# Row-at-a-time gathers on the sync queue: longer register loads, a respaced schedule, and a two-slot landing buffer

A Trainium2 kernel in raw Bass, reviewed for correctness before it was run.

## The reference

~~~python
import numpy as np
import jax
import jax.numpy as jnp
def _softmax(x, axis=-1):
    return jax.nn.softmax(x, axis=axis)
def _gelu(x):
    return jax.nn.gelu(x, approximate=True)
def _silu(x):
    return jax.nn.silu(x)
def _sigmoid(x):
    return jax.nn.sigmoid(x)
def _layernorm(x, axis=-1, eps=1e-05):
    m = jnp.mean(x, axis=axis, keepdims=True)
    v = jnp.var(x, axis=axis, keepdims=True)
    return (x - m) / jnp.sqrt(v + eps)
def _scatter_add(tgt, idx, src, axis=0):
    return tgt.at[idx].add(src)
def _segment_sum(src, seg, n):
    return jax.ops.segment_sum(src, seg, n)
kernel_name = 'mk_dlrm_tower_d1_rec_r8_786a94'
def setup_inputs(seed: int=0):
    np.random.seed(seed)
    _w = jnp.asarray
    def _rec_inputs():
        import jax
        import jax.numpy as jnp
        _tk = jax.random.key(seed)
        dense_ctx = jax.random.normal(jax.random.fold_in(_tk, 190), (2048, 16), jnp.float32)
        ids = jnp.stack([jax.random.randint(jax.random.fold_in(_tk, 200 + f), (2048,), 0, v, jnp.int32) for f, v in enumerate([12500, 12500, 125000, 12500, 1000, 1250, 1250, 12500, 1250, 12500, 1250, 1250, 12500, 1000, 1250, 12500, 1250, 12500, 1000, 1000, 1250, 1000, 1000, 1000, 1250, 1250, 1250])], axis=1)
        tbl_0 = 0.05 * jax.random.normal(jax.random.fold_in(_tk, 500 + 0), (12500, 128), jnp.float32)
        tbl_1 = 0.05 * jax.random.normal(jax.random.fold_in(_tk, 500 + 1), (12500, 128), jnp.float32)
        tbl_2 = 0.05 * jax.random.normal(jax.random.fold_in(_tk, 500 + 2), (125000, 128), jnp.float32)
        tbl_3 = 0.05 * jax.random.normal(jax.random.fold_in(_tk, 500 + 3), (12500, 128), jnp.float32)
        tbl_4 = 0.05 * jax.random.normal(jax.random.fold_in(_tk, 500 + 4), (1000, 128), jnp.float32)
        tbl_5 = 0.05 * jax.random.normal(jax.random.fold_in(_tk, 500 + 5), (1250, 128), jnp.float32)
        tbl_6 = 0.05 * jax.random.normal(jax.random.fold_in(_tk, 500 + 6), (1250, 128), jnp.float32)
        tbl_7 = 0.05 * jax.random.normal(jax.random.fold_in(_tk, 500 + 7), (12500, 128), jnp.float32)
        tbl_8 = 0.05 * jax.random.normal(jax.random.fold_in(_tk, 500 + 8), (1250, 128), jnp.float32)
        tbl_9 = 0.05 * jax.random.normal(jax.random.fold_in(_tk, 500 + 9), (12500, 128), jnp.float32)
        tbl_10 = 0.05 * jax.random.normal(jax.random.fold_in(_tk, 500 + 10), (1250, 128), jnp.float32)
        tbl_11 = 0.05 * jax.random.normal(jax.random.fold_in(_tk, 500 + 11), (1250, 128), jnp.float32)
        tbl_12 = 0.05 * jax.random.normal(jax.random.fold_in(_tk, 500 + 12), (12500, 128), jnp.float32)
        tbl_13 = 0.05 * jax.random.normal(jax.random.fold_in(_tk, 500 + 13), (1000, 128), jnp.float32)
        tbl_14 = 0.05 * jax.random.normal(jax.random.fold_in(_tk, 500 + 14), (1250, 128), jnp.float32)
        tbl_15 = 0.05 * jax.random.normal(jax.random.fold_in(_tk, 500 + 15), (12500, 128), jnp.float32)
        tbl_16 = 0.05 * jax.random.normal(jax.random.fold_in(_tk, 500 + 16), (1250, 128), jnp.float32)
        tbl_17 = 0.05 * jax.random.normal(jax.random.fold_in(_tk, 500 + 17), (12500, 128), jnp.float32)
        tbl_18 = 0.05 * jax.random.normal(jax.random.fold_in(_tk, 500 + 18), (1000, 128), jnp.float32)
        tbl_19 = 0.05 * jax.random.normal(jax.random.fold_in(_tk, 500 + 19), (1000, 128), jnp.float32)
        tbl_20 = 0.05 * jax.random.normal(jax.random.fold_in(_tk, 500 + 20), (1250, 128), jnp.float32)
        tbl_21 = 0.05 * jax.random.normal(jax.random.fold_in(_tk, 500 + 21), (1000, 128), jnp.float32)
        tbl_22 = 0.05 * jax.random.normal(jax.random.fold_in(_tk, 500 + 22), (1000, 128), jnp.float32)
        tbl_23 = 0.05 * jax.random.normal(jax.random.fold_in(_tk, 500 + 23), (1000, 128), jnp.float32)
        tbl_24 = 0.05 * jax.random.normal(jax.random.fold_in(_tk, 500 + 24), (1250, 128), jnp.float32)
        tbl_25 = 0.05 * jax.random.normal(jax.random.fold_in(_tk, 500 + 25), (1250, 128), jnp.float32)
        tbl_26 = 0.05 * jax.random.normal(jax.random.fold_in(_tk, 500 + 26), (1250, 128), jnp.float32)
        _rk = jax.random.fold_in(_tk, 7)
        W_top1 = 0.0521996 * jax.random.normal(jax.random.fold_in(_tk, 801), (367, 512), jnp.float32)
        W_top2 = 0.0441942 * jax.random.normal(jax.random.fold_in(_tk, 802), (512, 256), jnp.float32)
        W_top3 = 0.0625 * jax.random.normal(jax.random.fold_in(_tk, 803), (256, 1), jnp.float32)
        b_top1 = jnp.zeros((512,), jnp.float32)
        b_top2 = jnp.zeros((256,), jnp.float32)
        return (dense_ctx, ids, tbl_0, tbl_1, tbl_2, tbl_3, tbl_4, tbl_5, tbl_6, tbl_7, tbl_8, tbl_9, tbl_10, tbl_11, tbl_12, tbl_13, tbl_14, tbl_15, tbl_16, tbl_17, tbl_18, tbl_19, tbl_20, tbl_21, tbl_22, tbl_23, tbl_24, tbl_25, tbl_26, W_top1, b_top1, W_top2, b_top2, W_top3)
    dense_ctx, ids, tbl_0, tbl_1, tbl_2, tbl_3, tbl_4, tbl_5, tbl_6, tbl_7, tbl_8, tbl_9, tbl_10, tbl_11, tbl_12, tbl_13, tbl_14, tbl_15, tbl_16, tbl_17, tbl_18, tbl_19, tbl_20, tbl_21, tbl_22, tbl_23, tbl_24, tbl_25, tbl_26, W_top1, b_top1, W_top2, b_top2, W_top3 = _rec_inputs()
    def _L0_rec_setup():
        import jax, jax.numpy as jnp
        import numpy as np
        def _tri_indices(num_feas):
            return np.array([i * num_feas + j for j in range(1, num_feas) for i in range(j)], dtype=np.int32)
        key = jax.random.key(seed)
        batch, num_feas, embed_dim = (2048, 27, 128)
        inputs = jax.random.normal(key, (batch, num_feas, embed_dim), dtype=jnp.float32)
        return {'inputs': inputs, 'num_feas': num_feas}
    _L0_rec_all = _L0_rec_setup()
    _L0_rec_in = {k: v for k, v in _L0_rec_all.items() if k in ()}
    del _L0_rec_all
    return {'dense_ctx': dense_ctx, 'ids': ids, 'tbl_0': tbl_0, 'tbl_1': tbl_1, 'tbl_2': tbl_2, 'tbl_3': tbl_3, 'tbl_4': tbl_4, 'tbl_5': tbl_5, 'tbl_6': tbl_6, 'tbl_7': tbl_7, 'tbl_8': tbl_8, 'tbl_9': tbl_9, 'tbl_10': tbl_10, 'tbl_11': tbl_11, 'tbl_12': tbl_12, 'tbl_13': tbl_13, 'tbl_14': tbl_14, 'tbl_15': tbl_15, 'tbl_16': tbl_16, 'tbl_17': tbl_17, 'tbl_18': tbl_18, 'tbl_19': tbl_19, 'tbl_20': tbl_20, 'tbl_21': tbl_21, 'tbl_22': tbl_22, 'tbl_23': tbl_23, 'tbl_24': tbl_24, 'tbl_25': tbl_25, 'tbl_26': tbl_26, 'W_top1': W_top1, 'b_top1': b_top1, 'W_top2': W_top2, 'b_top2': b_top2, 'W_top3': W_top3}
def reference(dense_ctx, ids, tbl_0, tbl_1, tbl_2, tbl_3, tbl_4, tbl_5, tbl_6, tbl_7, tbl_8, tbl_9, tbl_10, tbl_11, tbl_12, tbl_13, tbl_14, tbl_15, tbl_16, tbl_17, tbl_18, tbl_19, tbl_20, tbl_21, tbl_22, tbl_23, tbl_24, tbl_25, tbl_26, W_top1, b_top1, W_top2, b_top2, W_top3):
    import jax
    import jax.numpy as jnp
    def _L0_rec_ref(inputs, num_feas):
        import jax, jax.numpy as jnp
        import numpy as np
        def _tri_indices(num_feas):
            return np.array([i * num_feas + j for j in range(1, num_feas) for i in range(j)], dtype=np.int32)
        dot = jnp.einsum('bnd,bmd->bnm', inputs, inputs)
        idx = jnp.asarray(_tri_indices(num_feas))
        flat = dot.reshape(inputs.shape[0], num_feas * num_feas)
        return flat[:, idx]
    e = jnp.stack([tbl_0[ids[:, 0]], tbl_1[ids[:, 1]], tbl_2[ids[:, 2]], tbl_3[ids[:, 3]], tbl_4[ids[:, 4]], tbl_5[ids[:, 5]], tbl_6[ids[:, 6]], tbl_7[ids[:, 7]], tbl_8[ids[:, 8]], tbl_9[ids[:, 9]], tbl_10[ids[:, 10]], tbl_11[ids[:, 11]], tbl_12[ids[:, 12]], tbl_13[ids[:, 13]], tbl_14[ids[:, 14]], tbl_15[ids[:, 15]], tbl_16[ids[:, 16]], tbl_17[ids[:, 17]], tbl_18[ids[:, 18]], tbl_19[ids[:, 19]], tbl_20[ids[:, 20]], tbl_21[ids[:, 21]], tbl_22[ids[:, 22]], tbl_23[ids[:, 23]], tbl_24[ids[:, 24]], tbl_25[ids[:, 25]], tbl_26[ids[:, 26]]], axis=1)
    z = _L0_rec_ref(e, 27)
    z = z.reshape(z.shape[0], -1)
    h = jnp.concatenate([z, dense_ctx], axis=1)
    h = jnp.maximum(h @ W_top1 + b_top1, 0.0)
    h = jnp.maximum(h @ W_top2 + b_top2, 0.0)
    y = h @ W_top3
    return y
_drawn_inputs = setup_inputs
def setup_inputs(seed=0):
    import zlib
    import numpy as np
    out = dict(_drawn_inputs(seed))
    spreads = {'b_top1': (0.0, 0.1), 'b_top2': (0.0, 0.1)}
    factors = {}
    for name, (base, spread) in spreads.items():
        noise = np.random.default_rng([zlib.crc32(name.encode()), seed]).standard_normal(out[name].shape)
        drawn = base * np.exp(spread * noise) if base else spread * noise
        out[name] = jnp.asarray(drawn.astype(out[name].dtype))
    for name, factor in factors.items():
        out[name] = (out[name] * factor).astype(out[name].dtype)
    return out
~~~

## The kernel before

This version passed the check below.

~~~python
from contextlib import ExitStack
import concourse.bass as bass
from concourse import mybir
P = 128
F32 = mybir.dt.float32
F32R = mybir.dt.float32r
I32 = mybir.dt.int32
ALU = mybir.AluOpType
ACT = mybir.ActivationFunctionType
ONE_HOT = (4, 13, 18, 19, 21, 22, 23, 5, 6, 8)
READ_IN_HALF = (7, 10, 10, 10, 10, 10, 10, 10)
ROWS = 125
BY_ROW = (5, 10, 15)
STRETCH = 8
def feature_order(feats):
    return [f for f in range(feats) if f not in ONE_HOT] + list(ONE_HOT[::-1])
def by_row_feature(feats):
    return feature_order(feats)[feats - max(READ_IN_HALF) - 1]
def chunking(feats):
    half = (feats - 1) // 2
    per_chunk = -(-feats // 3)
    return half, per_chunk
def w1_rows(feats, dense):
    half, per_chunk = chunking(feats)
    order = feature_order(feats)
    pairs = feats * (feats - 1) // 2
    rows = []
    for i in range(feats):
        rows.append(pairs + i if i < dense else -2 if i == dense else -1)
        for k in range(1, half + 1):
            a, b = sorted((order[i], order[(i + k) % feats]))
            rows.append(b * (b - 1) // 2 + a)
    return rows
def dlrm_tower(nc, dense, idx_rows, ids_hot, tables, w1, w2, b2, w3, y):
    T, FEATS = idx_rows.shape[1:]
    D = tables[0].shape[1]
    DENSE = dense.shape[2]
    KR, KC, H1 = w1.shape
    H2 = w2.shape[1]
    C1 = H1 // P
    TILE = P
    HALF, PER_CHUNK = chunking(FEATS)
    assert D == P and FEATS == 2 * HALF + 1 and KC * PER_CHUNK == FEATS and KR == PER_CHUNK * (HALF + 1)
    O = len(ONE_HOT)
    GATHERED = feature_order(FEATS)
    GF = FEATS - max(READ_IN_HALF)
    QUAD = 4
    QUADS = -(-GF // QUAD)
    assert QUADS == -(-(FEATS - min(READ_IN_HALF)) // QUAD) and READ_IN_HALF[1:] == (O,) * (T // 2 - 1)
    assert READ_IN_HALF[0] + KC >= O
    EB = 2
    HT = 2
    HALVES = T // HT
    HN = HT * TILE
    TB = 2 * HT
    PITCH = FEATS
    CH = [tables[f].shape[0] // ROWS for f in ONE_HOT]
    KINDS = sorted(set(CH))
    AT = [sum(CH[:o]) for o in range(O + 1)]
    GROUP = 2
    GROUPS = [c // GROUP for c in CH]
    SLOTS = 6
    LOOK = 1
    IDS = 6
    BANKS = 3
    J = 4
    GROUPS32 = TILE // J
    PER_BANK = GROUPS32 // 2
    WRAP = HALF
    FROWS = FEATS + WRAP
    assert all(tables[f].shape[0] == ROWS * c and c % GROUP == 0 for f, c in zip(ONE_HOT, CH))
    assert SLOTS >= LOOK * max(GROUPS)
    SPLIT = 112
    RAW = max(CH) * D
    RAWS = HT * TILE * PITCH // RAW
    WHOLE = RAWS
    assert len(READ_IN_HALF) == HALVES
    def hots_of(h):
        return range(READ_IN_HALF[h])
    def slot(o):
        return FEATS - 1 - o
    def quad(t, q):
        return range(q * QUAD, min(FEATS - len(hots_of(t // HT)), (q + 1) * QUAD))
    def gathers(t, q):
        return [s for s in quad(t, q) if not (t in BY_ROW and s == GF - 1)]
    def rows_landed(t, q):
        return sum(len(gathers(s, q)) for s in range(t % EB, t + 1, EB))
    def plan(t):
        h, odd = divmod(t + 1, HT)
        odd = 1 - odd
        hots = []
        if t == 0:
            hots = HOT0
        elif h < HALVES:
            both = hots_of(h)
            hots = [("hot", h, o) for o in (both[:len(both) // 2] if odd else both[len(both) // 2:])]
        dots = []
        if t > 0:
            dots = [[("dots", t - 1, 0, GROUPS32 // 2)], [], [("dots", t - 1, GROUPS32 // 2, GROUPS32)]]
        after = [[] for _ in range(QUADS)]
        if t > 1:
            after[0].append(("flat", t - 2))
        if t > 2 and odd:
            after[1].append(("layer1", t - 3))
            after[2].append(("layer1", t - 2))
        elif t > 2:
            after[1].append(("layer2", t - 4))
            after[2].append(("layer2", t - 3))
        if t == T - 1:
            return [("flat", t - 2), *dots[0], ("layer1", t - 3), ("quad", t, 0), *dots[2], ("layer1", t - 2),
                    ("quad", t, 1), ("layer2", t - 3), ("quad", t, 2), ("ring", t - 1), ("flat", t - 1),
                    ("layer2", t - 2), ("quad", t, 3), ("layer1", t - 1), ("quad", t, 4)]
        out = []
        for q in range(QUADS):
            mine = hots[len(hots) * q // QUADS:len(hots) * (q + 1) // QUADS]
            if t == 0:
                out += hots[len(hots) * (q + 1) // (QUADS + 1) if q else 0:len(hots) * (q + 2) // (QUADS + 1)]
            out.append(("quad", t, q))
            out += dots[q] if q < len(dots) else []
            out += after[q]
            if t > 0:
                out += mine
        if 0 < t < T - 1:
            out.append(("ring", t - 1))
        return out
    HOT0 = [("hot", 0, o) for o in hots_of(0)]
    END = [("dots", T - 1, 0, GROUPS32 // 2), ("layer2", T - 2), ("dots", T - 1, GROUPS32 // 2, GROUPS32), ("ring", T - 1), ("flat", T - 1), ("layer1", T - 1),
           ("layer2", T - 1)]
    ORDER = [step for t in range(T) for step in plan(t)] + END
    USE = {step: u for u, step in enumerate(step for step in ORDER if step[0] in ("quad", "hot"))}
    TURNED = {step: i + 1 for i, step in enumerate(s for s in USE if s[0] == "quad")}
    HOTS = [step for step in USE if step[0] == "hot"]
    BEFORE = [0]
    for _, _, o in HOTS:
        BEFORE.append(BEFORE[-1] + GROUPS[o])
    READ = {step: n for n, step in enumerate(HOTS)}
    EARLY = len(HOT0) + IDS
    SHARED = WHOLE + 2
    SPLIT_AT = {len(HOT0) + at: WHOLE + i for i, at in enumerate((0, 1, 2, 4, 6))}
    STRETCHES = TILE // STRETCH
    def due(n):
        done = []
        for i, t in enumerate(BY_ROW):
            last = min(len(HOT0) + O * (t + 1) // HT - O // HT, len(HOTS) + 1)
            done += [i * STRETCHES + m for m in range(STRETCHES) if last - STRETCHES + m == n]
        return done
    FIRST = [min(h for _, h, q in HOTS if q == o) for o in range(O)]
    ctx = ExitStack()
    with ctx:
        def sb(name, shape, dt=F32):
            return ctx.enter_context(nc.sbuf_tensor(name, shape, dt))
        def ps(name, shape):
            return ctx.enter_context(nc.psum_tensor(name, shape, F32))
        def sem(name):
            return ctx.enter_context(nc.semaphore(name))
        idx = sb("idx", [P, T, FEATS], I32)
        dense_sb = sb("dense_sb", [P, T, DENSE])
        emb = sb("emb", [P, EB, GF, D])
        tbl = sb("tbl", [P, 2, AT[O], D], F32R)
        ids = sb("ids", [P, IDS, HN], I32)
        one_hot = sb("one_hot", [P, SLOTS, GROUP, HN], F32R)
        row_i = sb("row_i", [P, len(KINDS), max(CH)], I32)
        row_of = sb("row_of", [P, len(KINDS), max(CH)])
        embT = sb("embT", [P, TB, TILE, PITCH])
        flat = sb("flat", [P, FROWS, 32])
        pairs = sb("pairs", [P, 2, FEATS, HALF + 1])
        flatT = sb("flatT", [P, KC, HT * TILE])
        h1T = sb("h1T", [P, C1, HT * TILE])
        h2 = sb("h2", [P, H2])
        y_sb = sb("y_sb", [P, T])
        w1_sb = sb("w1_sb", [P, KC, H1])
        w2_sb = sb("w2_sb", [P, C1, H2])
        w3_sb = sb("w3_sb", [P, H2])
        b2_sb = sb("b2_sb", [P, H2])
        ident = sb("ident", [P, P])
        one_by_one = sb("one_by_one", [P, D])
        embT_feats = embT[:, :, :, :].rearrange("p t c f -> p t f c")
        raw_space = embT[:, HT:TB, :, :].rearrange("p t c f -> p (t c f)")
        def gathered_row(t, s):
            if t in BY_ROW and s == GF - 1:
                return one_by_one[:, :]
            if s >= GF:
                return flatT[:, s - GF, t * D:(t + 1) * D]
            return emb[:, t % EB, s, :]
        def raw(o, a, b):
            if o >= WHOLE:
                home = (h1T, w2_sb, w1_sb, w1_sb, w1_sb)[o - WHOLE]
                return home[a:b, :, :].rearrange("p i j -> p (i j)")[:, 0:CH[o] * D]
            return raw_space[a:b, o * RAW:o * RAW + CH[o] * D]
        embT_ps = [ps(f"embT_ps{i}", [P, 512]) for i in range(BANKS)]
        gram_ps = ps("gram_ps", [P, 2, 512])
        flat_ps = ps("flat_ps", [P, 512])
        h1_ps = ps("h1_ps", [P, 512])
        h2_ps = ps("h2_ps", [P, H2])
        def by_column(c0, c1):
            view = gram_ps[:, :, 0:PER_BANK * FEATS].rearrange("p b (g c) -> p c b g", c=FEATS)
            return view[:, c0:c1, :, :]
        def ring():
            whole = flat[:, :, :]
            return bass.AP(whole.tensor, whole.offset + 32, [list(whole.ap[0]), [33, FEATS], [32, HALF]])
        ident_zeroed = sem("ident_zeroed")
        ident_ready = sem("ident_ready")
        rows_numbered = sem("rows_numbered")
        rows_ready = sem("rows_ready")
        gram_zeroed = sem("gram_zeroed")
        idx_first = sem("idx_first")
        idx_rest = sem("idx_rest")
        staged = [sem(f"staged{o}") for o in range(O)]
        high_ready = sem("high_ready")
        low_ready = sem("low_ready")
        ids_loaded = [sem(f"ids_loaded{b}") for b in range(IDS)]
        hot_built = sem("hot_built")
        hot_used = sem("hot_used")
        weights_loaded = sem("weights_loaded")
        dense_loaded = sem("dense_loaded")
        gathered = [[sem(f"gathered{b}_{q}") for q in range(QUADS)] for b in range(EB)]
        row_landed = sem("row_landed")
        turned = sem("turned")
        embT_ready = sem("embT_ready")
        dotted = sem("dotted")
        flat_filled = sem("flat_filled")
        dense_placed = sem("dense_placed")
        pairs_ready = sem("pairs_ready")
        flat_turned = sem("flat_turned")
        flatT_ready = sem("flatT_ready")
        h1_summed = sem("h1_summed")
        h1_ready = sem("h1_ready")
        h2_summed = sem("h2_summed")
        h2_ready = sem("h2_ready")
        y_ready = sem("y_ready")
        y_turned = sem("y_turned")
        y_in_rows = sem("y_in_rows")
        y_stored = sem("y_stored")
        WEIGHTS = 16 * 4
        block = ctx.enter_context(nc.Block())
        def halves_of(t):
            return t if t >= T - HT else t // HT * HT + HT - 1
        @block.sync
        def _(sp):
            def load_ids(n):
                _, h, o = HOTS[n]
                if n >= IDS:
                    sp.wait_ge(hot_built, BEFORE[n - IDS + 1])
                src = ids_hot[o:o + 1, h * HN:(h + 1) * HN].to_broadcast([P, HN])
                sp.dma_start(ids[:, n % IDS, :], src).then_inc(ids_loaded[n % IDS], 16)
            def load_table(o):
                if o > SHARED:
                    sp.wait_ge(low_ready, o)
                rows = tables[ONE_HOT[o]].rearrange("(p c) d -> p (c d)", p=ROWS)
                for a, b in ((0, SPLIT), (SPLIT, ROWS)):
                    sp.dma_start(raw(o, a, b), rows[a:b, :]).then_inc(staged[o], 16)
            row_ids = [sp.alloc_register(f"row_id{i}") for i in range(STRETCH)]
            f_row = by_row_feature(FEATS)
            def read_rows(m):
                n, r = divmod(m * STRETCH, TILE)
                t = BY_ROW[n]
                if n > 0 and r == 0:
                    sp.wait_ge(turned, TURNED["quad", BY_ROW[n - 1], QUADS - 1])
                sp.load(row_ids, ids_hot[O:O + 1, t * TILE + r:t * TILE + r + STRETCH])
                for i in range(STRETCH):
                    row = sp.snap(row_ids[i], min_val=0, max_val=tables[f_row].shape[0] - 1)
                    sp.dma_start(one_by_one[r + i:r + i + 1, :],
                                 tables[f_row][bass.ds(row, 1), :]).then_inc(row_landed, 16)
            sp.dma_start(idx[:, 0, :], idx_rows[:, 0, :]).then_inc(idx_first, 16)
            for o in range(SHARED + 1):
                load_table(o)
                if o < len(HOT0):
                    load_ids(o)
                if o == 2:
                    sp.dma_start(idx[:, 1:T, :], idx_rows[:, 1:T, :]).then_inc(idx_rest, 16)
            for n in range(len(HOT0), EARLY):
                load_ids(n)
            sp.dma_start(dense_sb[:, :, :], dense).then_inc(dense_loaded, 16)
            for n in range(EARLY, len(HOTS)):
                load_ids(n)
                if n == EARLY:
                    load_table(SHARED + 1)
                elif n == EARLY + 2:
                    load_table(SHARED + 2)
                    sp.wait_ge(hot_used, BEFORE[len(HOT0)])
                    sp.dma_start(w2_sb[:, :, :], w2.rearrange("(k p) n -> p k n", p=P)).then_inc(weights_loaded, 16)
                elif n == EARLY + 5:
                    sp.wait_ge(low_ready, O)
                    sp.dma_start(w1_sb[0:KR, :, :], w1).then_inc(weights_loaded, 16)
                    sp.dma_start(w3_sb[:, :], w3.to_broadcast([P, H2])).then_inc(weights_loaded, 16)
                    sp.dma_start(b2_sb[:, :], b2.to_broadcast([P, H2])).then_inc(weights_loaded, 16)
                for m in due(n):
                    read_rows(m)
            for m in due(len(HOTS)):
                read_rows(m)
            sp.wait_ge(y_in_rows, 1)
            sp.dma_start(y.rearrange("(t c) o -> t (c o)", c=TILE), h2[0:T, 0:TILE]).then_inc(y_stored, 16)
            sp.wait_ge(y_stored, 16)
        @block.gpsimd
        def _(pool):
            pool.memset(ident[:, :], 0.0).then_inc(ident_zeroed, 1)
            pool.wait_ge(ident_zeroed, 1)
            pool.affine_select(out=ident[:, :], in_=ident[:, :], compare_op=ALU.not_equal, fill=1.0, base=0,
                               pattern=[[-1, P]], channel_multiplier=1).then_inc(ident_ready, 1)
            for i, c in enumerate(KINDS):
                pool.iota(row_i[:, i, 0:c], pattern=[[1, c]], base=0, channel_multiplier=c).then_inc(rows_numbered, 1)
            for t in range(T):
                if t == 0:
                    pool.wait_ge(idx_first, 16)
                elif t == 1:
                    pool.wait_ge(idx_rest, 16)
                for q in range(QUADS):
                    if t >= EB and gathers(t, q):
                        pool.wait_ge(turned, TURNED["quad", t - EB, q])
                    for s in gathers(t, q):
                        f = GATHERED[s]
                        pool.indirect_dma_start(
                            gathered_row(t, s), None, tables[f][:, :],
                            bass.IndirectOffsetOnAxis(ap=idx[:, t, f:f + 1], axis=0),
                        ).then_inc(gathered[t % EB][q], 16)
        @block.tensor
        def _(pe):
            def bank_of(step):
                u = USE[step]
                if u >= BANKS:
                    pe.wait_ge(embT_ready, u - BANKS + 1)
                return embT_ps[u % BANKS]
            def read_table(h, o):
                out = bank_of(("hot", h, o))
                whole = h == 0 and o >= WHOLE
                if whole:
                    pe.wait_ge(staged[o], 32)
                elif h == FIRST[o] or h == 1 and o >= WHOLE:
                    pe.wait_ge(low_ready, o + 1)
                for i in range(GROUPS[o]):
                    k = BEFORE[READ["hot", h, o]] + i
                    pe.wait_ge(hot_built, k + 1)
                    for c in range(GROUP):
                        chunk = i * GROUP + c
                        if whole:
                            mm = pe.matmul(out[:, 0:HN], raw(o, 0, ROWS)[:, chunk * D:(chunk + 1) * D],
                                           one_hot[0:ROWS, k % SLOTS, c, :].bitcast(F32),
                                           start=(chunk == 0), stop=(chunk == CH[o] - 1))
                            continue
                        for part in range(2):
                            mm = pe.matmul(out[:, 0:HN], tbl[0:ROWS, part, AT[o] + chunk, :],
                                           one_hot[0:ROWS, k % SLOTS, c, :],
                                           start=(chunk == 0 and part == 0),
                                           stop=(chunk == CH[o] - 1 and part == 1))
                    mm.then_inc(hot_used, 1)
            def turn(t, q):
                if gathers(t, q):
                    pe.wait_ge(gathered[t % EB][q], 16 * rows_landed(t, q))
                if len(gathers(t, q)) < len(quad(t, q)):
                    pe.wait_ge(row_landed, 16 * TILE * (BY_ROW.index(t) + 1))
                out = bank_of(("quad", t, q))
                for i, s in enumerate(quad(t, q)):
                    mm = pe.transpose(out[:, i * P:(i + 1) * P], gathered_row(t, s), ident[:, :])
                mm.then_inc(turned, 1)
            def dots(t, first, end):
                if first == 0:
                    uses = [USE["quad", t, QUADS - 1], USE["hot", t // HT, hots_of(t // HT)[-1]]]
                    pe.wait_ge(embT_ready, max(uses) + 1)
                    if t == 0:
                        pe.wait_ge(gram_zeroed, 1)
                    else:
                        pe.wait_ge(flat_filled, 2 * t)
                for g in range(first, end):
                    b, at = divmod(g, PER_BANK)
                    for j in range(J):
                        rows = embT[:, t % TB, j * GROUPS32 + g, 0:FEATS]
                        mm = pe.matmul(gram_ps[32 * j:32 * j + FEATS, b, at * FEATS:(at + 1) * FEATS], rows, rows,
                                       start=True, stop=True)
                if end == GROUPS32:
                    mm.then_inc(dotted, 1)
            def turn_flat(t):
                pe.wait_ge(pairs_ready, t + 1)
                pe.wait_ge(dense_placed, t + 1)
                if t > 0:
                    pe.wait_ge(flatT_ready, t)
                rows = pairs[:, t % 2, :, :].rearrange("p i n -> p (i n)")
                for k in range(KC):
                    mm = pe.transpose(flat_ps[0:KR, k * TILE:(k + 1) * TILE], rows[:, k * KR:(k + 1) * KR], ident[:, :])
                mm.then_inc(flat_turned, 1)
            def layer1(n):
                alone = n >= T - HT
                pe.wait_ge(flatT_ready, n + 1 if alone else n // HT * HT + HT)
                if n == 0:
                    pe.wait_ge(weights_loaded, WEIGHTS)
                else:
                    pe.wait_ge(h1_ready, n)
                width = TILE if alone else HT * TILE
                x = flatT[0:KR, :, n % HT * TILE:(n % HT + 1) * TILE] if alone else flatT[0:KR, :, :]
                first, count = (0, C1) if alone else (n % HT * C1 // HT, C1 // HT)
                for i in range(count):
                    c = first + i
                    for k in range(KC):
                        mm = pe.matmul(h1_ps[:, i * width:(i + 1) * width], w1_sb[0:KR, k, c * P:(c + 1) * P],
                                       x[:, k, :], start=(k == 0), stop=(k == KC - 1))
                mm.then_inc(h1_summed, 1)
            def last_layer1():
                pe.wait_ge(flatT_ready, T)
                pe.wait_ge(h1_ready, T - 1)
                for c in range(C1):
                    out = (h1_ps, flat_ps)[c // 2]
                    for k in range(KC):
                        mm = pe.matmul(out[:, c % 2 * TILE:(c % 2 + 1) * TILE], w1_sb[0:KR, k, c * P:(c + 1) * P],
                                       flatT[0:KR, k, (T - 1) % HT * TILE:((T - 1) % HT + 1) * TILE],
                                       start=(k == 0), stop=(k == KC - 1))
                    if c % 2:
                        mm.then_inc(h1_summed, 1)
            def layer2(t):
                pe.wait_ge(h1_ready, halves_of(t) + 1)
                if t > 0:
                    pe.wait_ge(h2_ready, t)
                for k in range(C1):
                    if t == T - 1 and k == C1 // 2:
                        pe.wait_ge(h1_ready, T + 1)
                    mm = pe.matmul(h2_ps[:, :], h1T[:, k, t % HT * TILE:(t % HT + 1) * TILE], w2_sb[:, k, :],
                                   start=(k == 0), stop=(k == C1 - 1))
                mm.then_inc(h2_summed, 1)
            pe.wait_ge(ident_ready, 1)
            for kind, *of in ORDER:
                if kind == "quad":
                    turn(*of)
                elif kind == "hot":
                    read_table(*of)
                elif kind == "dots":
                    dots(*of)
                elif kind == "flat":
                    turn_flat(*of)
                elif kind == "layer1" and of[0] == T - 1:
                    last_layer1()
                elif kind == "layer1":
                    layer1(*of)
                elif kind == "layer2":
                    layer2(*of)
            pe.wait_ge(y_ready, T)
            pe.transpose(flat_ps[0:T, 0:TILE], y_sb[:, :], ident[:, :]).then_inc(y_turned, 1)
        @block.vector
        def _(dve):
            def split_low(o):
                dve.wait_ge(high_ready, o + 1)
                dve.tensor_tensor(tbl[0:ROWS, 1, AT[o]:AT[o + 1], :],
                                  raw(o, 0, ROWS).rearrange("p (c d) -> p c d", d=D),
                                  tbl[0:ROWS, 0, AT[o]:AT[o + 1], :].bitcast(F32),
                                  ALU.subtract).then_inc(low_ready, 1)
            def build(n):
                _, _, o = HOTS[n]
                of = ids[0:ROWS, n % IDS, :]
                dve.wait_ge(ids_loaded[n % IDS], 16 * (n // IDS + 1))
                for i in range(GROUPS[o]):
                    k = BEFORE[n] + i
                    if k >= SLOTS:
                        dve.wait_ge(hot_used, k - SLOTS + 1)
                    for c in range(GROUP):
                        chunk = i * GROUP + c
                        done = dve.tensor_scalar(one_hot[0:ROWS, k % SLOTS, c, :], of,
                                                 row_of[0:ROWS, KINDS.index(CH[o]), chunk:chunk + 1], None,
                                                 ALU.is_equal)
                    done.then_inc(hot_built, 1)
            def place_dense(t):
                if t == 0:
                    dve.wait_ge(dense_loaded, 16)
                if t >= 2:
                    dve.wait_ge(flat_turned, t - 1)
                dve.tensor_copy(pairs[:, t % 2, 0:DENSE, 0], dense_sb[:, t, :]).then_inc(dense_placed, 1)
            def layer3(t):
                dve.wait_ge(h2_summed, t + 1)
                if t == 0:
                    dve.wait_ge(weights_loaded, WEIGHTS)
                else:
                    dve.wait_ge(y_ready, t)
                dve.tensor_tensor(h2[:, :], h2_ps[:, :], b2_sb[:, :], ALU.add).then_inc(h2_ready, 1)
                dve.wait_ge(h2_ready, t + 1)
                dve.scalar_tensor_tensor(h2[:, :], h2[:, :], 0.0, w3_sb[:, :], ALU.max, ALU.mult,
                                         accum_out=y_sb[:, t:t + 1]).then_inc(y_ready, 1)
            def fill_flat(t):
                dve.wait_ge(dotted, t + 1)
                if t > 0:
                    dve.wait_ge(pairs_ready, t)
                dve.transpose(flat[:, 0:FEATS, :], by_column(0, FEATS)).then_inc(flat_filled, 1)
                dve.transpose(flat[:, FEATS:FROWS, :], by_column(0, WRAP)).then_inc(flat_filled, 1)
            dve.memset(pairs[:, :, DENSE + 1:FEATS, 0], 0.0)
            dve.memset(pairs[:, :, DENSE:DENSE + 1, 0], 1.0)
            dve.memset(gram_ps[:, :, :], 0.0).then_inc(gram_zeroed, 1)
            dve.wait_ge(rows_numbered, len(KINDS))
            for i, c in enumerate(KINDS):
                dve.tensor_copy(row_of[:, i, 0:c], row_i[:, i, 0:c]).then_inc(rows_ready, 1)
            dve.wait_ge(rows_ready, len(KINDS))
            for o in range(len(HOT0)):
                if o < WHOLE:
                    split_low(o)
                build(o)
            for kind, *of in ORDER:
                if kind == "hot" and READ["hot", of[0], of[1]] in SPLIT_AT:
                    split_low(SPLIT_AT[READ["hot", of[0], of[1]]])
                if kind == "hot" and READ["hot", of[0], of[1]] + LOOK >= len(HOT0):
                    n = READ["hot", of[0], of[1]] + LOOK
                    if n < len(HOTS):
                        build(n)
                elif kind == "dots" and of[2] == GROUPS32:
                    fill_flat(of[0])
                    place_dense(of[0])
                elif kind == "layer2":
                    layer3(*of)
            dve.wait_ge(y_turned, 1)
            dve.tensor_copy(h2[0:T, 0:TILE], flat_ps[0:T, 0:TILE]).then_inc(y_in_rows, 1)
        @block.scalar
        def _(act):
            def split_high(o):
                act.wait_ge(staged[o], 32)
                act.copy(tbl[0:ROWS, 0, AT[o]:AT[o + 1], :],
                         raw(o, 0, ROWS).rearrange("p (c d) -> p c d", d=D)).then_inc(high_ready, 1)
            def copy_hot(h, o):
                n = READ["hot", h, o]
                if h == 1:
                    act.wait_ge(low_ready, WHOLE)
                elif h > 1:
                    act.wait_ge(dotted, HT * (h - 1))
                act.wait_ge(hot_used, BEFORE[n + 1])
                at = h % 2 * HT
                act.copy(embT_feats[:, at:at + HT, slot(o), :],
                         embT_ps[USE["hot", h, o] % BANKS][:, 0:HN].rearrange("p (t c) -> p t c", t=HT),
                         ).then_inc(embT_ready, 1)
            def copy_quad(t, q):
                s = quad(t, q)
                n = len(s)
                act.wait_ge(turned, TURNED["quad", t, q])
                act.copy(embT_feats[:, t % TB, s[0]:s[0] + n, :],
                         embT_ps[USE["quad", t, q] % BANKS][:, 0:n * P].rearrange("p (f c) -> p f c", f=n),
                         ).then_inc(embT_ready, 1)
            def copy_ring(t):
                act.wait_ge(flat_filled, 2 * (t + 1))
                if t >= 2:
                    act.wait_ge(flat_turned, t - 1)
                act.copy(pairs[:, t % 2, :, 1:HALF + 1], ring()).then_inc(pairs_ready, 1)
            def copy_flat(t):
                act.wait_ge(flat_turned, t + 1)
                act.copy(flatT[0:KR, :, t % HT * TILE:(t % HT + 1) * TILE],
                         flat_ps[0:KR, 0:KC * TILE].rearrange("p (k c) -> p k c", k=KC)).then_inc(flatT_ready, 1)
            def relu1(n):
                act.wait_ge(h1_summed, n + 1)
                if n == T - 1:
                    at = n % HT * TILE
                    half = C1 // 2
                    act.activation(h1T[:, 0:half, at:at + TILE],
                                   h1_ps[:, 0:half * TILE].rearrange("p (k c) -> p k c", k=half),
                                   ACT.Relu).then_inc(h1_ready, 1)
                    act.wait_ge(h1_summed, n + 2)
                    act.activation(h1T[:, half:C1, at:at + TILE],
                                   flat_ps[:, 0:half * TILE].rearrange("p (k c) -> p k c", k=half),
                                   ACT.Relu).then_inc(h1_ready, 1)
                elif n >= T - HT:
                    act.activation(h1T[:, :, n % HT * TILE:(n % HT + 1) * TILE],
                                   h1_ps[:, :].rearrange("p (k c) -> p k c", k=C1), ACT.Relu).then_inc(h1_ready, 1)
                else:
                    first = n % HT * C1 // HT
                    act.activation(h1T[:, first:first + C1 // HT, :],
                                   h1_ps[:, :].rearrange("p (k c) -> p k c", k=C1 // HT),
                                   ACT.Relu).then_inc(h1_ready, 1)
            AHEAD = 3
            for o in range(AHEAD):
                split_high(o)
            for kind, *of in ORDER:
                if kind == "hot":
                    n = READ["hot", of[0], of[1]]
                    if n + AHEAD < WHOLE:
                        split_high(n + AHEAD)
                    elif n in SPLIT_AT:
                        split_high(SPLIT_AT[n])
                if kind == "quad":
                    copy_quad(*of)
                elif kind == "hot":
                    copy_hot(*of)
                elif kind == "ring":
                    copy_ring(*of)
                elif kind == "flat":
                    copy_flat(*of)
                elif kind == "layer1":
                    relu1(*of)
def kernel(**inputs):
    import numpy as np
    import concourse.bacc as bacc
    from concourse.bass_utils import run_bass_kernel_spmd
    arrays = {name: np.ascontiguousarray(a) for name, a in inputs.items()}
    batch, feats = arrays["ids"].shape
    ids, dense = arrays.pop("ids"), arrays.pop("dense_ctx")
    arrays["idx_rows"] = np.ascontiguousarray(ids.reshape(-1, P, feats).transpose(1, 0, 2))
    arrays["ids_hot"] = np.ascontiguousarray(ids.T[[*ONE_HOT, by_row_feature(feats)]])
    arrays["dense_rows"] = np.ascontiguousarray(dense.reshape(-1, P, dense.shape[1]).transpose(1, 0, 2))
    w1, b1 = arrays.pop("W_top1"), arrays.pop("b_top1")
    rows = np.concatenate([w1, np.zeros_like(b1)[None], b1[None]])
    half, per_chunk = chunking(feats)
    order = [len(w1) if r == -1 else len(w1) + 1 if r == -2 else r for r in w1_rows(feats, dense.shape[1])]
    arrays["W1_ring"] = np.ascontiguousarray(
        rows[order].reshape(-1, per_chunk * (half + 1), w1.shape[1]).transpose(1, 0, 2))
    for name in ("b_top2", "W_top3"):
        arrays[name] = arrays[name].reshape(1, -1)
    nc = bacc.Bacc("TRN2", target_bir_lowering=False, num_devices=1)
    ap = {name: nc.dram_tensor(f"in_{name}", a.shape, mybir.dt.from_np(a.dtype), kind="ExternalInput").ap()
          for name, a in arrays.items()}
    y = nc.dram_tensor("out_y", (batch, 1), F32, kind="ExternalOutput").ap()
    dlrm_tower(nc, ap["dense_rows"], ap["idx_rows"], ap["ids_hot"], [ap[f"tbl_{f}"] for f in range(feats)],
               ap["W1_ring"], ap["W_top2"], ap["b_top2"], ap["W_top3"], y)
    r = run_bass_kernel_spmd(nc, [{f"in_{name}": a for name, a in arrays.items()}], core_ids=[0])
    return r.results[0]["out_y"]
~~~

## The change

Three batch tiles (5, 10 and 15) fetch one feature's rows by register-addressed DMAs from the sync queue instead of indirect DMAs from GpSimd. The change loads 32 row ids per register load instead of 8, so fewer loads are paid for. It spaces the four resulting stretches five id loads apart and lets them finish closer to the tile that needs them. `one_by_one` gets two slots, so the sync queue need only wait for the transpose two uses back rather than the previous one.

~~~diff
--- before.py
+++ after.py
@@ -10,9 +10,9 @@
 ONE_HOT = (4, 13, 18, 19, 21, 22, 23, 5, 6, 8)
 READ_IN_HALF = (7, 10, 10, 10, 10, 10, 10, 10)
 ROWS = 125
 BY_ROW = (5, 10, 15)
-STRETCH = 8
+STRETCH = 32
 def feature_order(feats):
     return [f for f in range(feats) if f not in ONE_HOT] + list(ONE_HOT[::-1])
 def by_row_feature(feats):
     return feature_order(feats)[feats - max(READ_IN_HALF) - 1]
@@ -140,10 +140,10 @@
     STRETCHES = TILE // STRETCH
     def due(n):
         done = []
         for i, t in enumerate(BY_ROW):
-            last = min(len(HOT0) + O * (t + 1) // HT - O // HT, len(HOTS) + 1)
-            done += [i * STRETCHES + m for m in range(STRETCHES) if last - STRETCHES + m == n]
+            last = min(len(HOT0) + O * (t + 1) // HT - 2, len(HOTS))
+            done += [i * STRETCHES + m for m in range(STRETCHES) if last - O // HT * (STRETCHES - 1 - m) == n]
         return done
     FIRST = [min(h for _, h, q in HOTS if q == o) for o in range(O)]
     ctx = ExitStack()
     with ctx:
@@ -172,14 +172,14 @@
         w2_sb = sb("w2_sb", [P, C1, H2])
         w3_sb = sb("w3_sb", [P, H2])
         b2_sb = sb("b2_sb", [P, H2])
         ident = sb("ident", [P, P])
-        one_by_one = sb("one_by_one", [P, D])
+        one_by_one = sb("one_by_one", [P, 2, D])
         embT_feats = embT[:, :, :, :].rearrange("p t c f -> p t f c")
         raw_space = embT[:, HT:TB, :, :].rearrange("p t c f -> p (t c f)")
         def gathered_row(t, s):
             if t in BY_ROW and s == GF - 1:
-                return one_by_one[:, :]
+                return one_by_one[:, BY_ROW.index(t) % 2, :]
             if s >= GF:
                 return flatT[:, s - GF, t * D:(t + 1) * D]
             return emb[:, t % EB, s, :]
         def raw(o, a, b):
@@ -253,14 +253,14 @@
             f_row = by_row_feature(FEATS)
             def read_rows(m):
                 n, r = divmod(m * STRETCH, TILE)
                 t = BY_ROW[n]
-                if n > 0 and r == 0:
-                    sp.wait_ge(turned, TURNED["quad", BY_ROW[n - 1], QUADS - 1])
+                if n > 1 and r == 0:
+                    sp.wait_ge(turned, TURNED["quad", BY_ROW[n - 2], QUADS - 1])
                 sp.load(row_ids, ids_hot[O:O + 1, t * TILE + r:t * TILE + r + STRETCH])
                 for i in range(STRETCH):
                     row = sp.snap(row_ids[i], min_val=0, max_val=tables[f_row].shape[0] - 1)
-                    sp.dma_start(one_by_one[r + i:r + i + 1, :],
+                    sp.dma_start(one_by_one[r + i:r + i + 1, n % 2, :],
                                  tables[f_row][bass.ds(row, 1), :]).then_inc(row_landed, 16)
             sp.dma_start(idx[:, 0, :], idx_rows[:, 0, :]).then_inc(idx_first, 16)
             for o in range(SHARED + 1):
                 load_table(o)
~~~

## The check

The check is the build for the chip, then a run in the instruction-level simulator with its race detector on. The run must end, and the outputs must be finite and agree with the reference within bounds. The ways it can end:

A. it passes
B. a data race: two accesses to the same memory (SBUF, PSUM or DRAM) that nothing orders, a PSUM bank conflict among them
C. a semaphore race: a wait that different increments can meet, or an increment or clear that is not ordered with a wait and can change what the wait sees
D. deadlock or hang: instructions wait on each other for ever, whether the build finds the cycle, the simulator stops, or the run times out
E. NaN or inf turns up in an output or on the way
F. wrong values: finite, but they differ from the reference by more than the check allows
G. a read of memory that was never written or still holds another tile's data, or an access out of bounds
H. the build refuses the kernel: no space, an operand or instruction that the hardware rules do not allow, or a check of the builder such as low-precision accumulation
I. the chip stops the program with an error

## The review, before the run

Constants: T=16, QUADS=5, GF=17, HOT0 is 7 hots, and there are 77 hots in all. Groups number 28 in half 0 and 43 in each later half. Tile t (1 to 14) reads hots 7+5(t-1) to 6+5t, one after each quad.

**Schedule.** `due` gives n = 20, 25, 30, 35 for tile 5 and 45, 50, 55, 60 for tile 10. Tile 15 gets 62, 67, 72, 77, because `min(..., len(HOTS))` clamps 85 to 77. All values lie in the loop from EARLY=13 or in the trailing `due(len(HOTS))`. Each of the 12 stretches is issued once, 128 rows per tile.

**Deadlock.** Tile 5's last stretch follows `load_ids(35)`, which needs hot 29 built and so part of hot 28 used. That precedes `turn(5,4)`. Tile 10's last stretch needs hot 54 built, also before `turn(10,4)`. Safe.

**Data in `one_by_one`.** Tiles 5 and 15 share slot 0, and tile 10 uses slot 1. Tile 15's writes follow `sp.wait_ge(turned, TURNED["quad", BY_ROW[n - 2], QUADS - 1])`, which is `turn(5,4)`. The overwrite is ordered.

**`row_landed`, one semaphore for both slots.** PE waits `16 * TILE * (BY_ROW.index(t) + 1)`: 2048, 4096, 6144. A threshold identifies its own rows only if later rows cannot increment before the wait passes, or at least not before its own rows have all landed. The old wait on the previous tile's transpose gave that ordering; the new wait does not.

- Tile 10 against the wait for 2048: its first stretch follows `load_ids(45)`, which waits `hot_built` >= BEFORE[40] = 169. DVE's last build for that waits `hot_used` >= 163, inside hot 38 of tile 7. PE has long passed `turn(5,4)`, so this is ordered transitively.
- Tile 15 against the wait for 4096: its first stretch follows `load_ids(62)`, which waits `hot_built` >= BEFORE[57] = 243. The last group, k=242, waits `hot_used` >= 237. Hot 55 takes the count from 233 to 238, so 237 is its fourth of five groups. In `plan(10)`, `("quad", 10, 4)` comes after hot 55 and before hot 56. Nothing SP has waited for covers `turn(10,4)`.

SP may therefore issue 32 tile-15 rows, worth 512 increments, while PE still waits for 4096. That count can be met with tile-10 rows missing and tile-15 rows in their place. Tile 10's last 32 rows are issued at n=60, only two id loads earlier. Same-queue order does not help: the Trainium skill's DMA page says completion is not FIFO per issuing engine and advises one semaphore per in-flight slot. The buffer was doubled but the semaphore was not.

In the simulated timing the register load and DMA latency probably put tile-15 landings after the wait, so values would likely be right. The ordering is still absent. If the counts did mix, the transpose of slot 1 would also be an unordered read.

**Other semaphores.** `gathered`, `ids_loaded`, `hot_built`, `hot_used` and `turned` keep their counts. `gathers(10,4)` and `gathers(15,4)` are empty, as before.

**Space.** The SBUF tensors sum to about 212,336 bytes per partition with the extra 512. The skill's SBUF page gives about 208 KiB usable, 212,992 bytes. It fits with little left.

**Registers.** 32 SP registers are live across a stretch instead of 8. The number of `snap` calls is unchanged at 384. A limit on registers, or on the length of one `sp.load`, cannot be excluded from the code.

**Shapes and numerics.** `one_by_one[r + i:r + i + 1, n % 2, :]` is [1,128] and matches its source row. The transpose reads [128,128] with all partitions written. The arithmetic is unchanged.

Least trusted: `row_landed` at `turn(10,4)`, with `if n > 1 and r == 0` as the only guard.

A 0.14, B 0.07, C 0.63, D 0.02, E 0.01, F 0.02, G 0.01, H 0.09, I 0.01

Forecast: C.

## The result

The version failed with a semaphore race.

~~~text
SemaphoreRace: SP (I-2047) increments semaphore 139:row_landed from 4096 to 4112 and is not ordered after PE (I-6893)'s wait for it >= 4096, which can be met by SP (I-1096) (incremented it to 2064), SP (I-1103) (incremented it to 2080), SP (I-1110) (incremented it to 2096), SP (I-1117) (incremented it to 2112), SP (I-1124) (incremented it to 2128), SP (I-1131) (incremented it to 2144), SP (I-1138) (incremented it to 2160), SP (I-1145) (incremented it to 2176), SP (I-1152) (incremented it to 2192), SP (I-1159) (incremented it to 2208), SP (I-1166) (incremented it to 2224), SP (I-1173) (incremented it to 2240), SP (I-1180) (incremented it to 2256), SP (I-1187) (incremented it to 2272), SP (I-1194) (incremented it to 2288), SP (I-1201) (incremented it to 2304), SP (I-1208) (incremented it to 2320), SP (I-1215) (incremented it to 2336), SP (I-1222) (incremented it to 2352), SP (I-1229) (incremented it to 2368), SP (I-1236) (incremented it to 2384), SP (I-1243) (incremented it to 2400), SP (I-1250) (incremented it to 2416), SP (I-1257) (incremented it to 2432), SP (I-1264) (incremented it to 2448), SP (I-1271) (incremented it to 2464), SP (I-1278) (incremented it to 2480), SP (I-1285) (incremented it to 2496), SP (I-1292) (incremented it to 2512), SP (I-1299) (incremented it to 2528), [cut]
~~~

## The repair

A later version passed the same check. Against the failing version:

~~~diff
--- before.py
+++ after.py
@@ -214,7 +214,7 @@
         weights_loaded = sem("weights_loaded")
         dense_loaded = sem("dense_loaded")
         gathered = [[sem(f"gathered{b}_{q}") for q in range(QUADS)] for b in range(EB)]
-        row_landed = sem("row_landed")
+        row_landed = [sem(f"row_landed{b}") for b in range(2)]
         turned = sem("turned")
         embT_ready = sem("embT_ready")
         dotted = sem("dotted")
@@ -260,7 +260,7 @@
                 for i in range(STRETCH):
                     row = sp.snap(row_ids[i], min_val=0, max_val=tables[f_row].shape[0] - 1)
                     sp.dma_start(one_by_one[r + i:r + i + 1, n % 2, :],
-                                 tables[f_row][bass.ds(row, 1), :]).then_inc(row_landed, 16)
+                                 tables[f_row][bass.ds(row, 1), :]).then_inc(row_landed[n % 2], 16)
             sp.dma_start(idx[:, 0, :], idx_rows[:, 0, :]).then_inc(idx_first, 16)
             for o in range(SHARED + 1):
                 load_table(o)
@@ -347,7 +347,7 @@
                 if gathers(t, q):
                     pe.wait_ge(gathered[t % EB][q], 16 * rows_landed(t, q))
                 if len(gathers(t, q)) < len(quad(t, q)):
-                    pe.wait_ge(row_landed, 16 * TILE * (BY_ROW.index(t) + 1))
+                    pe.wait_ge(row_landed[BY_ROW.index(t) % 2], 16 * TILE * (BY_ROW.index(t) // 2 + 1))
                 out = bank_of(("quad", t, q))
                 for i, s in enumerate(quad(t, q)):
                     mm = pe.transpose(out[:, i * P:(i + 1) * P], gathered_row(t, s), ident[:, :])
~~~

## Why

**The count.** Every row DMA from the sync queue raises `row_landed` by 16, and each of tiles 5, 10 and 15 has 128 rows. The count after each tile is therefore 2048, 4096 and 6144. PE waits with `pe.wait_ge(row_landed, 16 * TILE * (BY_ROW.index(t) + 1))`. The value 4096 belongs to index 1, so the wait in the message is the one in `turn(10, 4)`. The step from 4096 to 4112 is the 257th increment, which is the first row of tile 15. The listed step to 2064 is the 129th, the first row of tile 10.

**The lost order.** A wait for 4096 means "all of tile 10 has landed" only if no row of tile 15 can add to the count before tile 10's rows have all landed. Before the change, `TURNED["quad", BY_ROW[n - 1], QUADS - 1]` made SP wait for `turn(10, 4)` before tile 15's first row, and this ordered both the buffer and the count. The second slot made the buffer safe with the use two back, so the guard became `if n > 1 and r == 0:` with `BY_ROW[n - 2]`. For tile 15 that is `turn(5, 4)`. The semaphore still served both slots.

**No other path replaces it.** Tile 15's first stretch is due at n = 62.

- `load_ids(62)` waits for `hot_built` >= BEFORE[57] = 243.
- The last group built for that count is k = 242, and DVE builds it after `hot_used` >= 237.
- Hot 55 moves `hot_used` from 233 to 238, so 237 is its fourth group.
- In `plan(10)`, hot 55 stands before `("quad", 10, 4)` and hot 56 after it.

SP can therefore issue tile 15's first 32 rows while PE has not yet passed the wait. The older schedule also began tile 15 at n = 62 (78 - 16), so the lost guard is what opened the gap. The margin is narrow: `load_ids(63)` would need `hot_used` >= 241, inside hot 56, and that lies after `turn(10, 4)`. A start at 63 is not run.

Tile 10 against the wait for 2048 is ordered by that kind of chain. Its first stretch, at n = 45, needs `hot_used` >= 163, reached in tile 7.

**The repair.** It makes `row_landed` a list of two semaphores, and all three changed lines are needed. The increment goes to `row_landed[n % 2]`. PE waits on `row_landed[BY_ROW.index(t) % 2]` for `16 * TILE * (BY_ROW.index(t) // 2 + 1)`.

Semaphore 1 now receives only tile 10's rows, 2048 in all, so no row of another tile can meet that wait. Semaphore 0 receives tile 5 up to 2048 and then tile 15 up to 4096. Tile 15's increments follow the existing wait for `turn(5, 4)`, which stands after PE's wait for 2048. The guard two uses back now covers the semaphore as well as the slot.

This is a cure: each wait again implies its own 128 rows. `STRETCH`, the new `due` and the shape of `one_by_one` stay as they were and needed no repair.

**Not settled.** The message is cut, so it does not show whether tile 15's increments are also listed as able to meet the wait. No run shows wrong values. Restoring the guard on the previous tile should also order the count, but would give up the overlap that the second slot allows; that combination is not run.

## On a chip

It could do harm: if tile 15's increments make up the count while some tile 10 rows are still in flight, PE would transpose bytes of slot 1 that those rows had not yet written. This rests on the Trainium skill's DMA page, which says that DMAs do not complete in issue order per engine and reports stale data on trn2 when two in-flight DMAs shared one semaphore. No run shows it for this kernel, and it needs some of tile 10's rows, the last of which are issued at n = 60, to be late.

## The review in hindsight

The review was right, in both the letter and the place. The deciding step was to treat the semaphore apart from the buffer. It first found the buffer ordered by the `BY_ROW[n - 2]` guard. It then asked of `row_landed` whether "later rows cannot increment before the wait passes".

It did not stop at the missing guard but looked for a transitive path through `hot_built` and `hot_used`. It found one for tile 10 (163, in tile 7) and none for tile 15 (237, in hot 55, just before `("quad", 10, 4)`). That separated the ordered pair from the unordered one, and the tool named exactly the second, with the increment from 4096 to 4112 against the wait for 4096.

It left open whether 32 registers or a longer `sp.load` would be refused. The repaired version keeps both, and keeps the larger buffer, and it passed; that closes the doubt about the build.

## What to carry to other kernels

When a buffer gains a slot and the wait that protected its reuse is moved back by one use, check every semaphore that the old wait also ordered. A cumulative count of DMA completions shared by all slots may not mean "my data landed" once later DMAs can add to it before the wait passes. Give each slot its own semaphore, recount the thresholds per slot, and check that each slot's next DMAs still follow the wait on its previous ones. Where order is said to come through other semaphores, work the chain out with numbers for each pair, since here one pair was ordered by a wide margin and the next was missed by one step of the schedule.
